# A change to a kernel

A Trainium2 kernel in raw Bass. Each change is traced through the code before it is run; then its result is given, and at the end why.

## The inputs

From the reference program:

~~~python
kernel_name = 'mk_prb_d4_jaxref_r8_3b6b15'
~~~

The reference program's inputs, by name, type and shape:

~~~text
L0_attn_x: float32 [4, 1024, 128]
L0_attn_Wk: float32 [128, 128]
L0_attn_Wv: float32 [128, 128]
L0_attn_Wq: float32 [128, 128]
L0_attn_Wout: float32 [128, 128]
L0_attn_W0: float32 [128, 128]
L0_attn_W1: float32 [128, 128]
L0_attn_Wg_decay: float32 [1, 128]
L0_attn_bg_decay: float32 [1]
L0_attn_Wg_lr: float32 [1, 128]
L0_attn_bg_lr: float32 [1]
L0_attn_Wg_mom: float32 [1, 128]
L0_attn_bg_mom: float32 [1]
L0_ffn_w12: float32 [8, 512, 128]
L0_ffn_w3: float32 [8, 128, 256]
L0_ffn_gate_w: float32 [8, 128]
L1_attn_Wq: float32 [128, 128]
L1_attn_bq: float32 [128]
L1_attn_Wk: float32 [128, 128]
L1_attn_bk: float32 [128]
L1_attn_Wv: float32 [128, 128]
L1_attn_bv: float32 [128]
L1_attn_Wo: float32 [128, 128]
L1_attn_bo: float32 [128]
L1_ffn_w_gate: int32 [384, 128]
L1_ffn_w_up: int32 [384, 128]
L1_ffn_w_down: int32 [128, 384]
L2_attn_ln_g: float32 [128]
L2_attn_ln_b: float32 [128]
L2_attn_mix_w: float32 [128, 1, 3]
L2_attn_mix_b: float32 [128]
L2_attn_Wi: float32 [128, 128]
L2_attn_bi: float32 [128]
L2_attn_Wsin: float32 [128, 32]
L2_attn_bsin: float32 [32]
L2_attn_Wd: float32 [128, 32]
L2_attn_bd: float32 [32]
L2_attn_Wsel: float32 [128, 32]
L2_attn_bsel: float32 [32]
L2_attn_Wso: float32 [32, 128]
L2_attn_bso: float32 [128]
L2_attn_Wg: float32 [128, 128]
L2_attn_bg: float32 [128]
L2_attn_Wout: float32 [128, 128]
L2_attn_bout: float32 [128]
L2_ffn_w_gate: int32 [384, 128]
L2_ffn_w_up: int32 [384, 128]
L2_ffn_w_down: int32 [128, 384]
L3_attn_pos_phases: float32 [2048, 128]
L3_attn_Wpv: float32 [128, 128]
L3_attn_bpv: float32 [128]
L3_attn_Wk: float32 [128, 128]
L3_attn_bk: float32 [128]
L3_attn_Wkv: float32 [128, 128]
L3_attn_bkv: float32 [128]
L3_attn_Wg1: float32 [256, 128]
L3_attn_bg1: float32 [128]
L3_attn_Wg2: float32 [128, 1]
L3_attn_bg2: float32 [1]
L3_attn_Wb1: float32 [128, 64]
L3_attn_bb1: float32 [64]
L3_attn_Wb2: float32 [64, 2]
L3_attn_bb2: float32 [2]
L3_attn_ln_g: float32 [128]
L3_attn_ln_b: float32 [128]
L3_attn_Wo: float32 [128, 128]
L3_attn_bo: float32 [128]
L3_ffn_w_gate: float32 [352, 128]
L3_ffn_w_up: float32 [352, 128]
L3_ffn_w_down: float32 [128, 352]
~~~

## The kernel

This version passes the check below. Parts that the changes do not touch are left out, as marked.

~~~python
import numpy as np
import concourse.bass as bass
from concourse import mybir
from contextlib import ExitStack
D = 128
T = 512
NT = 8
NB = 4
SEQ = 1024
E = 8
EH = 256
FH = 384
# ... lines 13 to 37 left out
def stage(last, names, rounds=1):
    names = names.split()
    plain = [n.rstrip("<>") for n in names]
    early = [i for i, n in enumerate(names) if n.endswith("<")]
    late = [i for i, n in enumerate(names) if n.endswith(">")]
    shift = {p: n.endswith(">") - n.endswith("<") for n, p in zip(names, plain)}
    first = early[0] if early else 0
    base = last + len(names) - first if early else last
    return {"names": plain, "n": len(names), "base": base, "shift": shift, "next": [first],
            "end": base + rounds * len(names) + (late[-1] + 1 if late else 0)}
def step(s, name, then=None):
    i, n = s["names"].index(name), s["n"]
    assert s["next"][0] == i, (name, s["names"][s["next"][0]])
    s["next"][0] = (i + 1) % n if then is None else s["names"].index(then)
    return 1 + (s["next"][0] - i - 1) % n
def done(s, name, t=0):
    return (t + s["shift"][name]) * s["n"] + (s["base"] + 1 + s["names"].index(name))
def free(s, name, t):
    assert s["base"] >= s["n"] * 2
    return done(s, name, t) - s["n"]
START = 60
def build(nc, x_dram, pack_dram, ints_dram, rows_dram, sel_dram, out_dram):
# ... lines 60 to 62 left out
    ctx = ExitStack()
    with ctx:
        def sb(name, shape, dt=f32):
            return ctx.enter_context(nc.sbuf_tensor(name, shape, dt))
        def sem(name):
            return ctx.enter_context(nc.semaphore(name))
        bank = [ctx.enter_context(nc.psum_tensor(f"bank{i}", [128, 512], f32)) for i in range(8)]
        W = sb("W", [128, bounds[-1]])
        IW = sb("IW", [128, 6 * FH], i32)
        ROWS = sb("ROWS", [128, 262])
        SEL = sb("SEL", [128, E * 128], bf16)
        def w(name, a=0, b=None, p=128):
            c, n = at[name]
            return W[0:p, c + a:c + (n if b is None else b)]
        ident, center, mean_col = w("ident"), w("center"), w("mean")
        X = sb("X", [128, NT * T])
        XN = sb("XN", [128, NT * T])
        FW = w("w12", 0, 6 * FH)
        cen = sb("cen", [128, T])
        sq = sb("sq", [128, T])
        nv = sb("nv", [128, 8])
        ny = sb("ny", [128, 8])
        nt = sb("nt", [128, 8])
        xn = [sb("xn0", [128, T]), sb("xn1", [128, T])]
        S = [sb(f"s{i}", [128, T]) for i in range(20)]
# ... lines 88 to 92 left out
        KE = sb("KE", [128, 2, 4, 256])
        KF = sb("KF", [128, 2, 4, 128])
        Q2 = [sb("Q20", [128, T]), sb("Q21", [128, T])]
        KVM = sb("KVM", [128, 3 * 128])
        COS, SIN = w("w3", 0, SEQ), w("w3", SEQ, 2 * SEQ)
        HAL = sb("HAL", [128, SEQ + 2])
        XSH = sb("XSH", [128, SEQ + 1])
        KC = sb("KC", [128, SEQ + 1])
        KS = sb("KS", [128, SEQ + 1])
        QWT = sb("QWT", [128, 2 * QH + 3 * 128])
        QT = w("w12", 6 * FH, 6 * FH + 4 * QH).rearrange("p (a c) -> p a c", a=4)
        QV, QE = (XN[:, i * 4 * QH:(i + 1) * 4 * QH].rearrange("p (a c) -> p a c", a=4) for i in range(2))
        QS = sb("QS", [128, 88])
        QR = sb("QR", [128, 88])
# ... lines 107 to 113 stand in the diff
        def each_tile(names):
            return " ".join(f"{n}.{j}" for j in range(2) for n in names.split())
        def early(names):
            return " ".join(n + "<" for n in names.split())
        ROOT = "n0 n1 n2 n3 n4 n5 n6 n7 n8 n9 n10 n11"
        ROOT2, ROOTG = ROOT.replace("n", "m"), ROOT.replace("n", "g")
        QUANT = "amax scale recip nudge v exp magic sum round out"
        quant = lambda p: " ".join(p + n for n in QUANT.split())
        up = stage(START, "fold")
# ... lines 123 to 130 left out
                                     "g0a g0b g0c w0n w0t fold1 fold2 p1 p2 pick1 pick2 prob hi r1 mid r2 lo identb "
                                     + " ".join(f"p24_{i}" for i in range(NT)))
        half = range(2 * E)
        mp = stage(wp["end"], "u " + " ".join(
            (f"pb{s // 2} " if s % 2 == 0 else "") + f"h{s}" + (f" w{s - 1}" if s else "") for s in half) + " w15", NT)
        ma = stage(wa["end"], "us " + " ".join((f"pb{s // 2} " if s % 2 == 0 else "") + f"sil{s}" for s in half), NT)
        md = stage(wd["end"], " ".join(f"gated{s}" for s in half) + " x", NT)
        ml = stage(START, " ".join(f"weighted{s}" for s in half), NT)
        rp = stage(mp["end"], "qg qu qd")
# ... lines 140 to 149 stand in the diff
        ba = stage(aa["end"], "xs.0 dt.0 dsig.0 st.0 u.0 g.0 sq.0< cens.0< xs.1 dt.1 dsig.1 st.1 u.1 g.1 sq.1< cens.1< "
                   "fs0.0 fs1.0 fs2.0 sq2.0< cens2.0< sq2.1< cens2.1< fs0.1 fs1.1 fs2.1 h.0< c0.0< h.1< c0.1<", NB)
        bd = stage(ad["end"], "drive.0 scan.0 ss.0 drive.1 scan.1 ss.1 fh0.0 " + early(ROOT) + " yu.0 gy.0 bl.0 fh1.0 "
                   "xn.0< fh2.0 xn.1< x.0 fh0.1 yu.1 " + early(ROOT2) + " gy.1 bl.1 fh1.1 xh.0< fh2.1 xh.1< x.1 "
                   "c1.0< c2.0< c1.1< c2.1<", NB)
        bl = stage(al["end"], "xo.0 xo.1", NB)
        cp = stage(bp["end"], "vg bz tc0> tc1> tc2> down> trq gct gcs gu0 gu1 cen< var< spread< gu2 gu3 cen2 var2 spread2 wo "
                              "kv< gin< bh< key< pv< tr<", NT)
        ca = stage(ba["end"], "vgt bwt tq0> tq1> tq2> xqt sq< cens< fs0 fs1 fs2 sq2 cens2 ln fs3 "
# ... lines 159 to 162 left out
        cl = stage(bl["end"], "wc ws rc rs pos tc ts ksum", NT)
        def tile_of(tensor, t):
            return tensor[:, bass.ds(t * T, T)]
        def blk(ap, i):
            return ap[:, i * 128:(i + 1) * 128]
        def centre(pe, P, name, src, then=None):
            pe.matmul(bank[0][:], center, src, start=True, stop=True).then_inc(pe_done, step(P, name, then))
        def variance(pe, P, name, squares, then=None):
            for k, tile in enumerate(squares):
# ... lines 172 to 180 stand in the diff
            pe.wait_ge(dve_done, last)
            centre(pe, P, "cen" + s, src)
            pe.wait_ge(act_done, done(A, "sq" + s, t))
            variance(pe, P, "var" + s, [sq])
            pe.wait_ge(dve_done, done(V, "n11" + s, t))
            spread(pe, P, "spread" + s, 0, then)
        def norm_scalar(act, P, A, t, s="", k="", then=None):
            act.wait_ge(pe_done, done(P, "cen" + k + s, t))
            act.activation(sq[:], bank[0][:], ACT.Square).then_inc(act_done, step(A, "sq" + k + s))
            act.activation(cen[:], bank[0][:], ACT.Copy).then_inc(act_done, step(A, "cens" + k + s, then))
        def root_vector(dve, V, t, src, low, op, s="", r=ROOT, ny=ny, then=None):
# ... lines 192 to 206 left out
        def norm_vector(dve, P, A, V, t, out, name, s="", r=ROOT, k="", then=None):
            dve.wait_ge(pe_done, done(P, "var" + k + s, t))
            root_vector(dve, V, t, bank[1][:, 0:4], 1e-5, ALU.add, s, r)
            dve.wait_ge(pe_done, done(P, "spread" + k + s, t))
            dve.wait_ge(act_done, done(A, "cens" + k + s, t))
            dve.tensor_tensor(out, bank[1][:], cen[:], ALU.mult).then_inc(dve_done, step(V, name + s, then))
        def quantize(dve, V, t, v, n, tmp, scales, recips, out, p, s="", then=None):
# ... lines 214 to 246 left out
        def gradients_tensor(pe):
# ... lines 248 to 253 left out
            def body(t, j, last):
# ... lines 255 to 261 left out
                    centre(pe, gp, "cen", tile_of(X, t + 1))
# ... lines 263 to 297 left out
            centre(pe, gp, "cen", tile_of(X, 0), "var")
# ... lines 299 to 303 left out
        def gradients_scalar(act):
# ... lines 305 to 308 left out
            def body(t, j, last):
                act.wait_ge(pe_done, done(gp, "pre", t))
                act.activation(a1[:], bank[2][:], ACT.Silu).then_inc(act_done, step(ga, "a1", "th" if last else None))
                if not last:
                    act.wait_ge(pe_done, done(gp, "cen", t + 1))
                    act.activation(sq[:], bank[0][:], ACT.Square).then_inc(act_done, step(ga, "sq"))
                act.wait_ge(pe_done, done(gp, "pretok", t))
                act.activation(th[:], bank[3][:], ACT.Tanh, scale=0.5).then_inc(act_done, step(ga, "th"))
                act.activation(a1tok[:], bank[3][:], ACT.Silu).then_inc(act_done, step(ga, "a1tok", "xntok" if last else None))
                if not last:
                    act.activation(cen[:], bank[0][:], ACT.Copy).then_inc(act_done, step(ga, "cens"))
                act.wait_ge(pe_done, done(gp, "xntok", t))
                act.activation(xntok[:], bank[7][:], ACT.Copy).then_inc(act_done, step(ga, "xntok"))
# ... lines 322 to 325 left out
        def gradients_vector(dve):
# ... lines 327 to 332 left out
            def root(t, then=None):
                dve.wait_ge(pe_done, done(gp, "var", t))
                root_vector(dve, gd, t, bank[1][:, 0:4], 1e-5, ALU.add, then=then)
            def product(t, j, then=None):
                dve.wait_ge(pe_done, done(gp, "spread", t))
                dve.wait_ge(act_done, done(ga, "cens", t))
                dve.tensor_tensor(xn[j][:], bank[1][:], cen[:], ALU.mult).then_inc(dve_done, step(gd, "xn", then))
            def save(t, j, then=None):
                dve.wait_ge(dve_done, done(gd, "xn", t))
                dve.tensor_copy(tile_of(XN, t), xn[j][:]).then_inc(dve_done, step(gd, "saved", then))
            def body(t, j, last):
# ... lines 344 to 477 left out
        def before(st, name, s, t, back, n=2 * E):
            return done(st, f"{name}{s - back}", t) if s >= back else free(st, f"{name}{s - back + n}", t)
        def experts_tensor(pe):
            pe.wait_ge(dve_done, done(wd, "p24_7"))
            pe.wait_ge(moe_in, 32)
            with pe.Fori(0, NB) as b:
                for j in range(2):
                    t = b * 2 + j
                    xt = tile_of(XN, t)
                    y = bank[6 + j]
                    def down(s):
# ... lines 489 to 563 left out
        def later_vector(dve):
# ... lines 565 to 587 left out
            dve.tensor_copy(QdT[0:96, 256:384], bank[2][0:96, 256:384]).then_inc(dve_done, step(rd, "qd"))
            dve.memset(HAL[:, 0:1], 0.0).then_inc(dve_done, step(rd, "hal0"))
            dve.memset(HAL[:, SEQ + 1:SEQ + 2], 0.0).then_inc(dve_done, step(rd, "hal1"))
            dve.memset(XSH[:, 0:1], 0.0).then_inc(dve_done, step(rd, "xsh0"))
            dve.memset(KC[:, 0:1], 0.0).then_inc(dve_done, step(rd, "kc0"))
            dve.memset(KS[:, 0:1], 0.0).then_inc(dve_done, step(rd, "ks0"))
            dve.tensor_tensor(smalls[0:64, 16:17], w("l3_Wb2", 0, 1, 64), w("l3_Wb2", 1, 2, 64), ALU.subtract).then_inc(dve_done, step(rd, "wdiff"))
            dve.tensor_scalar(smalls[:, 17:18], w("l2_bg"), 0.5, None, ALU.mult)
            dve.memset(smalls[:, 21:22], 0.5)
            dve.tensor_scalar(Wso4, Wso4, -0.25, None, ALU.mult)
            dve.tensor_scalar(smalls[0:96, 18:19], w("l2_b3", p=96), 0.5, None, ALU.mult)
            dve.tensor_scalar(smalls[:, 19:20], ROWS[:, 3:4], 0.5, None, ALU.mult).then_inc(dve_done, step(rd, "hb"))
# ... lines 600 to 738 stand in the diff
        xs2, dt2, st2 = S[6:8], S[8:10], S[10:12]
        xh2, sig2, ss2 = [S[12], S[18]], Q2, [KE2[:], half_of(XSH, 0)]
        dr2, yu2 = half_of(KS, 0), CT[:]
# ... lines 742 to 751 stand in the diff
                j = int(j)
                second = kind[-1] == "2"
                two = "2" if second else ""
                if kind == "cen" or kind == "cen2":
                    if j:
                        pe.wait_ge(act_done, done(ba, "cens" + two + ".0", b))
                    elif second:
                        pe.wait_ge(act_done, done(ba, "cens.1", b))
                    if second:
                        pe.wait_ge(dve_done, done(bd, f"xn.{j}", b))
                    centre(pe, bp, name, tile_of(XN if second else X, b * 2 + j), then)
                elif kind == "var" or kind == "var2":
                    pe.wait_ge(act_done, done(ba, "sq" + two + ".1", b))
                    variance(pe, bp, name, sq2, then)
                else:
                    if j:
                        pe.wait_ge(dve_done, done(bd, ("xh" if second else "xn") + ".0", b))
                    else:
# ... lines 770 to 786 stand in the diff
                    if j:
                        pe.wait_ge(act_done, done(ba, "g.0", b))
# ... lines 789 to 795 stand in the diff
                    if j == 0:
                        pe.wait_ge(act_done, done(ba, "g.1", b))
                    up(0, s, j, "y" + s)
                    next_norm(("var", "var2")[j])
                    pe.wait_ge(dve_done, done(bd, "ss" + s, b))
                    pe.matmul(bank[5][:], Wso4, ss2[j][low, :], start=True, stop=True).then_inc(pe_done, step(bp, "y" + s))
                    up(1, s, j, "gu2" + s)
                    next_norm(("spread.0", "spread2.0")[j])
                    pe.wait_ge(dve_done, done(bd, "fh0" + s, b))
                    up(2, s, j, "out" + s)
                    next_norm(("spread.1", "spread2.1")[j])
                    pe.wait_ge(dve_done, done(bd, "bl" + s, b))
                    if j:
                        pe.wait_ge(dve_done, done(bd, "x.0", b))
                    pe.matmul(bank[7][:], w("l2_Wout"), bl2[j], start=True, stop=False)\
# ... lines 811 to 821 stand in the diff
            first = "cen.0 cen.1 var spread.0 spread.1 cen2.0 cen2.1 var2 spread2.0 spread2.1 s3.0".split()
            for i in range(10):
                norm(first[i], 0, first[i + 1])
            sequences(pe, body)
        def norm2_tensor(pe, P, A, V, src, t):
            centre(pe, P, "cen2", src)
            pe.wait_ge(act_done, done(A, "sq2", t))
            variance(pe, P, "var2", [sq])
            pe.wait_ge(dve_done, done(V, "m11", t))
            spread(pe, P, "spread2")
        def norm2_scalar(act, P, A, t):
            act.wait_ge(pe_done, done(P, "cen2", t))
# ... lines 834 to 841 left out
        def space_scalar(act):
            def squares(b, k, j, then=None):
                act.wait_ge(pe_done, done(bp, f"cen{k}.{j}", b))
                act.activation(sq2[j], bank[0][:], ACT.Square).then_inc(act_done, step(ba, f"sq{k}.{j}", then and f"cens{k}.{j}"))
                act.activation(cen2[j], bank[0][:], ACT.Copy).then_inc(act_done, step(ba, f"cens{k}.{j}", then))
# ... lines 847 to 854 left out
            def body(b, last):
                for j in range(2):
# ... lines 857 to 861 left out
                    act.wait_ge(act_done, done(ba, "dt" + s, b))
                    act.activation(sig2[j][low, :], dt2[j][low, :], ACT.Identity, bias=smalls[low, 21:22], scale=0.5)\
                       .then_inc(act_done, step(ba, "dsig" + s))
                    act.activation(st2[j][low, :], bank[4][64:96, :], ACT.Tanh, bias=smalls[64:96, 18:19], scale=0.5)\
                       .then_inc(act_done, step(ba, "st" + s))
                    act.wait_ge(pe_done, done(bp, "u" + s, b))
                    act.activation(u2[j][:], bank[2][:], ACT.Tanh, bias=w("l2_bi")).then_inc(act_done, step(ba, "u" + s))
                    act.wait_ge(pe_done, done(bp, "g" + s, b))
                    act.activation(g2[j][:], bank[3][:], ACT.Tanh, bias=smalls[:, 17:18], scale=0.5)\
                       .then_inc(act_done, step(ba, "g" + s, ("xs.1", "fs0.0")[j] if last else None))
                    if not last:
# ... lines 873 to 881 stand in the diff
                if not last:
                    taps(b + 1)
            squares(0, "", 0, "sq.1")
            squares(0, "", 1, "sq2.0")
            squares(0, "2", 0, "sq2.1")
            squares(0, "2", 1, "h.0")
            taps(0, "xs.0")
            sequences(act, body)
        def space_vector(dve):
            def root(b, k, then=None):
                dve.wait_ge(pe_done, done(bp, "var" + k, b))
                root_vector(dve, bd, b, bank[1][:, 0:8], 1e-5, ALU.add, "", ROOT2 if k else ROOT, then=then)
            def product(b, k, j, then=None):
                dve.wait_ge(pe_done, done(bp, f"spread{k}.{j}", b))
                dve.wait_ge(act_done, done(ba, f"cens{k}.{j}", b))
                out = xh2[j][:] if k else tile_of(XN, b * 2 + j)
                dve.tensor_tensor(out, bank[1][:], cen2[j], ALU.mult).then_inc(dve_done, step(bd, ("xh" if k else "xn") + f".{j}", then))
            def taps(b, then=None):
                for j in range(2):
                    tap = lambda k: HAL[:, T * j + k:T * j + k + T]
                    dve.wait_ge(act_done, done(ba, f"c0.{j}", b))
                    dve.scalar_tensor_tensor(MIX[j][:], tap(1), w("l2_mix", 1, 2), MIX[j][:], ALU.mult, ALU.add)\
                       .then_inc(dve_done, step(bd, f"c1.{j}"))
                    dve.wait_ge(dve_done, done(bd, f"c1.{j}", b))
                    dve.wait_ge(act_done, done(ba, "h.1", b))
                    dve.scalar_tensor_tensor(MIX[j][:], tap(2), w("l2_mix", 2, 3), MIX[j][:], ALU.mult, ALU.add)\
# ... lines 908 to 916 stand in the diff
                    if j:
                        dve.wait_ge(dve_done, done(bd, "scan.0", b))
                    dve.scalar_tensor_tensor(dr2[low, :], dt2[j][low, :], 1.0, xs2[j][low, :], ALU.subtract, ALU.mult)\
                       .then_inc(dve_done, step(bd, "drive" + s))
                    dve.wait_ge(dve_done, done(bd, "drive" + s, b))
                    dve.tensor_tensor_scan(STATE[j][low, :], sig2[j][low, :], dr2[low, :], 0.0 if j == 0 else STATE[0][low, T - 1:T],
                                           ALU.mult, ALU.add).then_inc(dve_done, step(bd, "scan" + s))
                    dve.wait_ge(dve_done, done(bd, "scan" + s, b))
                    dve.scalar_tensor_tensor(ss2[j][low, :], st2[j][low, :], 1.0, STATE[j][low, :], ALU.add, ALU.mult)\
                       .then_inc(dve_done, step(bd, "ss" + s))
                for j in range(2):
                    s = f".{j}"
                    xt = tile_of(X, b * 2 + j)
# ... lines 930 to 961 left out
        def space_gpsimd(pool):
            with pool.Fori(0, NB) as b:
                for j in range(2):
                    xt = tile_of(X, b * 2 + j)
# ... lines 966 to 987 left out
        def phase_tensor(pe):
            def norm(t):
                pe.wait_ge(act_done, done(ca, "tq1", t - 2))
                norm_tensor(pe, cp, ca, cd, tile_of(X, t), t, done(cd, "xh", t - 2))
            def project(t, j):
                x_, before_ = XSH[:, shifted(j)], XSH[:, shifted(j, -1)]
# ... lines 994 to 1007 left out
            def down(t, beside=True):
                pe.wait_ge(dve_done, done(cd, "h_out", t))
                for c in range(3):
                    to = (bank[0], bank[1], bank[4])[c]
# ... lines 1012 to 1020 left out
            def body(t, j, first, last):
# ... lines 1022 to 1067 left out
                norm_tensor(pe, cp, ca, cd, tile_of(X, 0), 0, bd["end"], then="kv")
                project(0, 0)
            peeled_rounds(pe, start, body, lambda: down(NT - 1, False))
        def phase_scalar(act):
# ... lines 1072 to 1091 left out
            def body(t, j, first, last):
                def silu(i, then=None):
                    act.wait_ge(pe_done, done(cp, f"gu{i}", t))
                    if i >= 2:
                        act.wait_ge(dve_done, done(cd, f"fh{i - 2}", t))
                    act.activation(fs3[i % 2][:, 0:QH], GB[i % 2][0][:, 0:QH], ACT.Silu).then_inc(act_done, step(ca, f"fs{i}", then))
# ... lines 1098 to 1121 left out
        def phase_vector(dve):
            flat = lambda a: a.rearrange("p a c -> p (a c)")
            def update(t, j):
                xt = tile_of(X, t)
                dve.tensor_tensor(xt, xt, XSH[:, shifted(j)], ALU.add).then_inc(dve_done, step(cd, "xo"))
                dve.wait_ge(dve_done, done(cd, "xo", t))
                dve.wait_ge(pe_done, done(cp, "down", t))
                dve.scalar_tensor_tensor(xt, bank[2][:], w("l3_bo"), xt, ALU.add, ALU.add).then_inc(dve_done, step(cd, "x"))
            def norm(t, j):
                dve.wait_ge(pe_done, done(cp, "tr", t - 1))
                norm_vector(dve, cp, ca, cd, t, XSH[:, shifted(j)], "xn")
            def body(t, j, first, last):
# ... lines 1134 to 1137 left out
                def gated(i):
                    dve.wait_ge(act_done, done(ca, f"fs{i}", t))
                    dve.tensor_tensor(QV[:, i, :], fs3[i % 2][:, 0:QH], GB[i % 2][1][:, 0:QH], ALU.mult)\
                       .then_inc(dve_done, step(cd, f"fh{i}"))
# ... lines 1142 to 1173 left out
                dve.tensor_tensor(bl3[:], bl3[:], bws3[:], ALU.mult).then_inc(dve_done, step(cd, "bd"))
# ... lines 1175 to 1184 left out
        def phase_gpsimd(pool):
            def body(t, j):
# ... lines 1187 to 1329 left out
~~~

## The check

Each version is built for the chip and then run in the instruction-level simulator with its race detector on. The run must end, and the outputs must be finite and agree with the reference within bounds. A version can fail by a data race, a semaphore race, a deadlock, NaN or inf, wrong values, a read of memory that it has not written, or a refusal by the build. The simulator fills memory that was never written with NaN and refuses most reads of bytes that still belong to an earlier tile.

## Change 1, to the kernel above

~~~diff
--- before.py
+++ after.py
@@ -107,7 +107,7 @@
         KE2, CT, bl3, bhs3, qx_tmp = (sb(n, [128, T]) for n in ("KE2", "CT", "bl3", "bhs3", "qx_tmp"))
         STATE = [sb("st0", [128, T]), sb("st1", [128, T])]
         HALFPI = sb("HALFPI", [128, 1])
-        nyg = sb("nyg", [128, 4])
+        nyg = sb("nyg", [128, 8])
         consts_in, x_in, l0_in, moe_in, rest_in, out_stored = (
             sem(n) for n in ("consts_in", "x_in", "l0_in", "moe_in", "rest_in", "out_stored"))
         pe_done, act_done, dve_done, pool_done = (sem(n) for n in ("pe_done", "act_done", "dve_done", "pool_done"))
@@ -140,10 +140,12 @@
         ra = stage(ma["end"], "sin cos")
         rd = stage(md["end"], "deq k0 k1 r0 r1 r2 clip absr " + quant("g_") + " " + quant("u_") + " " + quant("d_")
                    + " qg qu qd hal0 hal1 xsh0 kc0 ks0 wdiff hb hb2 ones")
-        ap = stage(rp["end"], each_tile("cen var spread q k v") + " kvt ks m " + each_tile("ctx z zb gu0 gu1 gu2 down"), NB)
-        aa = stage(ra["end"], each_tile("sq cens qe qr ke") + " " + each_tile("ctx fs0 fs1 fs2"), NB)
-        ad = stage(rd["end"], each_tile(ROOT + " xn qmn kb vb kmn kf") + " kvt ks m "
-                   + each_tile("zr xc xb fh0 fh1 fh2 x"), NB)
+        ap = stage(rp["end"], "q.0 k.0 v.0 q.1 k.1 v.1 cen.0< gu0.0 cen.1< kvt ks gu1.0 z var< m gu2.0 zb.0 ctx.0 spread.0< "
+                   "down.0 spread.1< gu0.1 ctx.1 gu1.1 gu2.1 zb.1 down.1", NB)
+        aa = stage(ra["end"], "qe.0 qr.0 ke.0 qe.1 qr.1 ke.1 sq.0< cens.0< fs0.0 sq.1< cens.1< fs1.0 fs2.0 ctx.0 save.0< "
+                   "fs0.1 ctx.1 fs1.1 save.1< fs2.1", NB)
+        ad = stage(rd["end"], "qmn.0 kb.0 vb.0 kmn.0 qmn.1 kb.1 vb.1 kmn.1 kf.0 kf.1 fh0.0 kvt ks zr " + early(ROOT)
+                   + " m fh1.0 xc.0 xb.0 xn.0< fh2.0 xn.1< x.0 fh0.1 fh1.1 fh2.1 xc.1 xb.1 x.1", NB)
         al = stage(ml["end"], "q.0 q.1", NB)
         bp = stage(ap["end"], "s3.0 u.0 g.0 cen.0< s3.1 u.1 g.1 cen.1< gu0.0 var< y.0 gu1.0 spread.0< gu2.0 spread.1< "
                    "out.0 cen2.0< down.0 cen2.1< gu0.1 var2< y.1 gu1.1 spread2.0< gu2.1 spread2.1< out.1 down.1", NB)
@@ -172,9 +174,9 @@
                 for i in range(4):
                     m = pe.matmul(bank[1][:, 4 * k + i:4 * k + i + 1], blk(tile, i), mean_col, start=True, stop=True)
             m.then_inc(pe_done, step(P, name, then))
-        def spread(pe, P, name, k=0, then=None):
+        def spread(pe, P, name, k=0, then=None, to=bank[1], column=ny):
             for i in range(4):
-                m = pe.matmul(blk(bank[1], i), ny[:, 4 * k + i:4 * k + i + 1].to_broadcast([128, 128]), ident,
+                m = pe.matmul(blk(to, i), column[:, 4 * k + i:4 * k + i + 1].to_broadcast([128, 128]), ident,
                               start=True, stop=True)
             m.then_inc(pe_done, step(P, name, then))
         def norm_tensor(pe, P, A, V, src, t, last, s="", then=None):
@@ -600,139 +602,225 @@
             dve.tensor_scalar(smalls[:, 20:21], ROWS[:, 4:5], ROWS[:, 5:6], 0.5, ALU.subtract, ALU.mult).then_inc(dve_done, step(rd, "hb2"))
             dve.memset(ONES[:], 1.0).then_inc(dve_done, step(rd, "ones"))
         fsil, fh = S[13:15], S[15:18]
-        def ffn_up(pe, P, V, t, layer, c, j, banks, s):
+        def ffn_up(pe, P, layer, c, x_, banks, name, then=None):
             base = (layer - 1) * 3 * FH
-            pe.matmul(banks[0][:], FW[:, base + 128 * c:base + 128 * c + 128], xn[j][:], start=True, stop=True)
-            pe.matmul(banks[1][:], FW[:, base + FH + 128 * c:base + FH + 128 * c + 128], xn[j][:], start=True, stop=True)\
-              .then_inc(pe_done, step(P, f"gu{c}{s}"))
-        def ffn_down(pe, P, V, t, layer, s, start):
+            pe.matmul(banks[0][:], FW[:, base + 128 * c:base + 128 * c + 128], x_, start=True, stop=True)
+            pe.matmul(banks[1][:], FW[:, base + FH + 128 * c:base + FH + 128 * c + 128], x_, start=True, stop=True)\
+              .then_inc(pe_done, step(P, name, then))
+        def ffn_down(pe, P, V, t, layer, s, start, then=None):
             base = (layer - 1) * 3 * FH + 2 * FH
             for c in range(3):
                 pe.wait_ge(dve_done, done(V, f"fh{c}{s}", t))
                 m = pe.matmul(bank[7][:], FW[:, base + 128 * c:base + 128 * c + 128], fh[c][:],
                               start=(start and c == 0), stop=(c == 2))
-            m.then_inc(pe_done, step(P, "down" + s))
-        def ffn_scalar(act, P, A, V, t, c, bank_, s):
+            m.then_inc(pe_done, step(P, "down" + s, then))
+        def ffn_scalar(act, P, A, t, c, gate, s, then=None):
             act.wait_ge(pe_done, done(P, f"gu{c}{s}", t))
-            act.wait_ge(dve_done, done(V, f"fh{c - 2}{s}", t) if c >= 2 else free(V, "x.1", t) if s == ".0" else done(V, "fh2.0", t))
-            act.activation(fsil[c % 2][:], bank_[:], ACT.Silu).then_inc(act_done, step(A, f"fs{c}{s}"))
-        def ffn_vector(dve, A, V, t, c, bank_, s):
+            act.activation(fsil[c % 2][:], gate[:], ACT.Silu).then_inc(act_done, step(A, f"fs{c}{s}", then))
+        def ffn_vector(dve, A, V, t, c, up_, s, then=None):
             dve.wait_ge(act_done, done(A, f"fs{c}{s}", t))
-            dve.tensor_tensor(fh[c][:], fsil[c % 2][:], bank_[:], ALU.mult).then_inc(dve_done, step(V, f"fh{c}{s}"))
-        qmn, qe, qr, kmn, ctxs, xcs = S[0], S[1], S[2], S[3], S[4], S[5]
+            dve.tensor_tensor(fh[c][:], fsil[c % 2][:], up_[:], ALU.mult).then_inc(dve_done, step(V, f"fh{c}{s}", then))
+        def sequences(engine, body):
+            with engine.Fori(0, NB - 1) as b:
+                body(b, False)
+            body(NB - 1, True)
+        qmn, qe, qr, kmn, ctxs, xcs = (S[2 * i:2 * i + 2] for i in range(6))
+        cen1, sq1 = [cen, S[12]], [sq, S[18]]
         kvts, kscol, Ms = KVM[:, 0:128], KVM[:, 256:257], KVM[:, 128:256]
-        F1 = ((bank[4], bank[5]), (bank[6], bank[1]), (bank[4], bank[5]))
+        F1 = ((bank[5], bank[6]), (bank[3], bank[4]), (bank[5], bank[6]))
         def linear_tensor(pe):
-            pe.wait_ge(dve_done, done(rd, "ones"))
-            with pe.Fori(0, NB) as b:
+            def norm(name, b, then=None):
+                if name == "cen.0":
+                    pe.wait_ge(act_done, done(aa, "cens.1", b - 1))
+                elif name == "cen.1":
+                    pe.wait_ge(act_done, done(aa, "cens.0", b))
+                if name == "var":
+                    pe.wait_ge(act_done, done(aa, "sq.1", b))
+                    variance(pe, ap, name, sq1, then)
+                elif name[:3] == "cen":
+                    centre(pe, ap, name, tile_of(X, b * 2 + int(name[-1])), then)
+                else:
+                    pe.wait_ge(dve_done, done(ad, "xn.0" if name == "spread.1" else "n11", b))
+                    spread(pe, ap, name, int(name[-1]), then)
+            def body(b, last):
+                def next_norm(name):
+                    if not last:
+                        norm(name, b + 1)
+                def up(c, j, then=None):
+                    ffn_up(pe, ap, 1, c, tile_of(XN, b * 2 + j), F1[c], f"gu{c}.{j}", then if last else None)
                 for j in range(2):
                     s = f".{j}"
-                    norm_tensor(pe, ap, aa, ad, tile_of(X, b * 2 + j), b,
-                                free(ad, "x.1", b) if j == 0 else done(ad, "kf.0", b), s)
                     pe.wait_ge(dve_done, done(ad, "xn" + s, b))
                     if j:
                         pe.wait_ge(act_done, done(aa, "qr.0", b))
-                        pe.wait_ge(dve_done, done(ad, "vb.0", b))
                     pe.matmul(bank[2][:], w("l1_WqT"), xn[j][:], start=True, stop=True).then_inc(pe_done, step(ap, "q" + s))
+                    pe.wait_ge(dve_done, done(ad, "vb.0", b) if j else done(ad, "xc.1", b - 1))
                     for i in range(4):
                         m = pe.matmul(bank[3 + i // 2][:, 256 * (i % 2):256 * (i % 2) + 256], blk(xn[j], i), w("l1_WkvT"),
                                       start=True, stop=True)
                         if i % 2:
-                            m.then_inc(pe_done, step(ap, "kv"[i // 2] + s))
+                            m.then_inc(pe_done, step(ap, "kv"[i // 2] + s, "gu0.0" if last and j and i == 3 else None))
+                next_norm("cen.0")
+                pe.wait_ge(act_done, done(aa, "save.0", b))
+                up(0, 0, "kvt")
+                next_norm("cen.1")
                 pe.wait_ge(dve_done, done(ad, "kf.1", b))
                 for n in range(8):
-                    m = pe.matmul(bank[5][:, 0:128], KE[:, n // 4, n % 4, 128:256], KF[:, n // 4, n % 4, :],
+                    m = pe.matmul(bank[2][:, 0:128], KE[:, n // 4, n % 4, 128:256], KF[:, n // 4, n % 4, :],
                                   start=(n == 0), stop=(n == 7))
                 m.then_inc(pe_done, step(ap, "kvt"))
                 for n in range(8):
-                    m = pe.matmul(bank[6][:, 0:1], KF[:, n // 4, n % 4, :], w("one"), start=(n == 0), stop=(n == 7))
+                    m = pe.matmul(bank[2][:, 128:129], KF[:, n // 4, n % 4, :], w("one"), start=(n == 0), stop=(n == 7))
                 m.then_inc(pe_done, step(ap, "ks"))
-                pe.wait_ge(dve_done, done(ad, "kvt", b))
-                pe.matmul(bank[7][:, 0:128], kvts, w("l1_WoT"), start=True, stop=True).then_inc(pe_done, step(ap, "m"))
+                up(1, 0)
+                pe.wait_ge(dve_done, done(ad, "ks", b))
+                pe.wait_ge(pool_done, done(al, "q.1", b))
+                for n in range(8):
+                    m = pe.matmul(bank[2][:, 136 + n:137 + n], blk(Q2[n // 4], n % 4), kscol, start=True, stop=True)
+                m.then_inc(pe_done, step(ap, "z", "m" if last else None))
+                next_norm("var")
+                pe.matmul(bank[2][:, 256:384], kvts, w("l1_WoT"), start=True, stop=True).then_inc(pe_done, step(ap, "m"))
                 for j in range(2):
                     s = f".{j}"
-                    pe.wait_ge(dve_done, done(ad, "m", b))
-                    pe.wait_ge(pool_done, done(al, "q" + s, b))
-                    pe.wait_ge(pool_done, done(al, "q.1", b))
                     if j:
+                        up(0, 1)
+                        pe.wait_ge(act_done, done(aa, "ctx.0", b))
+                        pe.matmul(bank[2][:], Ms, Q2[j][:], start=True, stop=True).then_inc(pe_done, step(ap, "ctx" + s))
                         pe.wait_ge(dve_done, done(ad, "xc.0", b))
-                    pe.matmul(bank[2][:], Ms, Q2[j][:], start=True, stop=True).then_inc(pe_done, step(ap, "ctx" + s))
-                    for i in range(4):
-                        m = pe.matmul(bank[3][:, i:i + 1], blk(Q2[j], i), kscol, start=True, stop=True)
-                    m.then_inc(pe_done, step(ap, "z" + s))
-                    pe.wait_ge(dve_done, done(ad, "zr" + s, b))
-                    for i in range(4):
-                        m = pe.matmul(blk(bank[3], i), ny[:, i:i + 1].to_broadcast([128, 128]), ident, start=True, stop=True)
-                    m.then_inc(pe_done, step(ap, "zb" + s))
-                    if j:
-                        pe.wait_ge(dve_done, done(ad, "x.0", b))
-                    for c in range(3):
-                        if c == 2:
-                            pe.wait_ge(dve_done, done(ad, "fh0" + s, b))
-                        ffn_up(pe, ap, ad, b, 1, c, j, F1[c], s)
-                    ffn_down(pe, ap, ad, b, 1, s, True)
+                        up(1, 1)
+                    pe.wait_ge(dve_done, done(ad, "fh0" + s, b))
+                    up(2, j)
+                    pe.wait_ge(dve_done, done(ad, "zr", b))
+                    pe.wait_ge(dve_done, done(ad, "fh1" + s, b))
+                    spread(pe, ap, "zb" + s, j, to=bank[3], column=nyg)
+                    if j == 0:
+                        pe.wait_ge(dve_done, done(ad, "m", b))
+                        pe.matmul(bank[2][:], Ms, Q2[j][:], start=True, stop=True)\
+                          .then_inc(pe_done, step(ap, "ctx" + s, "down.0" if last else None))
+                        next_norm("spread.0")
+                    pe.wait_ge(dve_done, done(ad, "x.0", b) if j else done(ad, "x.1", b - 1))
+                    ffn_down(pe, ap, ad, b, 1, s, True, "gu0.1" if last and not j else None)
+                    if j == 0:
+                        next_norm("spread.1")
+            pe.wait_ge(dve_done, done(rd, "ones"))
+            first = "cen.0 cen.1 var spread.0 spread.1 q.0".split()
+            for i in range(5):
+                norm(first[i], 0, first[i + 1])
+            sequences(pe, body)
         def linear_scalar(act):
-            with act.Fori(0, NB) as b:
+            def squares(b, j, then=None):
+                act.wait_ge(pe_done, done(ap, f"cen.{j}", b))
+                act.activation(sq1[j][:], bank[0][:], ACT.Square).then_inc(act_done, step(aa, f"sq.{j}"))
+                act.activation(cen1[j][:], bank[0][:], ACT.Copy).then_inc(act_done, step(aa, f"cens.{j}", then))
+            def save(b, j, then=None):
+                act.wait_ge(dve_done, done(ad, f"xn.{j}", b))
+                act.activation(tile_of(XN, b * 2 + j), xn[j][:], ACT.Copy).then_inc(act_done, step(aa, f"save.{j}", then))
+            def body(b, last):
+                def silu(c, j, then=None):
+                    ffn_scalar(act, ap, aa, b, c, F1[c][0], f".{j}", then if last else None)
+                def context(j, then=None):
+                    act.wait_ge(pe_done, done(ap, f"ctx.{j}", b))
+                    act.activation(ctxs[j][:], bank[2][:], ACT.Copy).then_inc(act_done, step(aa, f"ctx.{j}", then if last else None))
                 for j in range(2):
                     s = f".{j}"
-                    norm_scalar(act, ap, aa, b, s)
                     act.wait_ge(dve_done, done(ad, "qmn" + s, b))
-                    act.wait_ge(pool_done, free(al, "q.1", b) if j == 0 else done(al, "q.0", b))
-                    act.activation(qe[:], qmn[:], ACT.Exp).then_inc(act_done, step(aa, "qe" + s))
-                    act.activation(qr[:], bank[2][:], ACT.Relu, bias=w("l1_bq")).then_inc(act_done, step(aa, "qr" + s))
+                    act.activation(qe[j][:], qmn[j][:], ACT.Exp).then_inc(act_done, step(aa, "qe" + s))
+                    act.activation(qr[j][:], bank[2][:], ACT.Relu, bias=w("l1_bq")).then_inc(act_done, step(aa, "qr" + s))
                     act.wait_ge(dve_done, done(ad, "kmn" + s, b))
-                    act.activation(kmn[:], kmn[:], ACT.Exp).then_inc(act_done, step(aa, "ke" + s))
+                    act.activation(kmn[j][:], kmn[j][:], ACT.Exp).then_inc(act_done, step(aa, "ke" + s, "fs0.0" if last and j else None))
+                if not last:
+                    squares(b + 1, 0)
+                silu(0, 0, "fs1.0")
+                if not last:
+                    squares(b + 1, 1)
+                silu(1, 0)
+                silu(2, 0)
+                context(0, "fs0.1")
+                if not last:
+                    save(b + 1, 0)
+                silu(0, 1)
+                context(1)
+                silu(1, 1, "fs2.1")
+                if not last:
+                    save(b + 1, 1)
+                silu(2, 1)
+            squares(0, 0, "sq.1")
+            squares(0, 1, "save.0")
+            save(0, 0, "save.1")
+            save(0, 1, "qe.0")
+            sequences(act, body)
+        def linear_vector(dve):
+            def root(b, then=None):
+                dve.wait_ge(pe_done, done(ap, "var", b))
+                root_vector(dve, ad, b, bank[1][:, 0:8], 1e-5, ALU.add, then=then)
+            def product(b, j, then=None):
+                dve.wait_ge(pe_done, done(ap, f"spread.{j}", b))
+                dve.wait_ge(act_done, done(aa, f"cens.{j}", b))
+                dve.tensor_tensor(xn[j][:], bank[1][:], cen1[j][:], ALU.mult).then_inc(dve_done, step(ad, f"xn.{j}", then))
+            def body(b, last):
+                def gated(c, j, then=None):
+                    ffn_vector(dve, aa, ad, b, c, F1[c][1], f".{j}", then if last else None)
+                def attended(j, then=None):
+                    xt = tile_of(X, b * 2 + j)
+                    dve.wait_ge(pe_done, done(ap, f"zb.{j}", b))
+                    dve.wait_ge(act_done, done(aa, f"ctx.{j}", b))
+                    dve.tensor_tensor(xcs[j][:], bank[3][:], ctxs[j][:], ALU.mult).then_inc(dve_done, step(ad, f"xc.{j}"))
+                    dve.wait_ge(dve_done, done(ad, f"xc.{j}", b))
+                    dve.scalar_tensor_tensor(xt, xcs[j][:], w("l1_bo"), xt, ALU.add, ALU.add)\
+                       .then_inc(dve_done, step(ad, f"xb.{j}", then if last else None))
+                def update(j, then=None):
+                    xt = tile_of(X, b * 2 + j)
+                    dve.wait_ge(pe_done, done(ap, f"down.{j}", b))
+                    dve.wait_ge(dve_done, done(ad, f"xb.{j}", b))
+                    dve.tensor_tensor(xt, xt, bank[7][:], ALU.add).then_inc(dve_done, step(ad, f"x.{j}", then if last else None))
+                bkv = ROWS[:, 6:262].unsqueeze(1).to_broadcast([128, 2, 256])
                 for j in range(2):
                     s = f".{j}"
-                    act.wait_ge(pe_done, done(ap, "ctx" + s, b))
-                    act.wait_ge(dve_done, free(ad, "xc.1", b) if j == 0 else done(ad, "xc.0", b))
-                    act.activation(ctxs[:], bank[2][:], ACT.Copy).then_inc(act_done, step(aa, "ctx" + s))
-                    for c in range(3):
-                        ffn_scalar(act, ap, aa, ad, b, c, F1[c][0], s)
-        def linear_vector(dve):
-            with dve.Fori(0, NB) as b:
-                for j in range(2):
-                    s = f".{j}"
-                    norm_vector(dve, ap, aa, ad, b, xn[j][:], "xn", s)
                     dve.wait_ge(pe_done, done(ap, "q" + s, b))
-                    dve.tensor_scalar(qmn[:], bank[2][:], w("l1_bq"), 0.0, ALU.add, ALU.min).then_inc(dve_done, step(ad, "qmn" + s))
-                    bkv = ROWS[:, 6:262].unsqueeze(1).to_broadcast([128, 2, 256])
+                    dve.tensor_scalar(qmn[j][:], bank[2][:], w("l1_bq"), 0.0, ALU.add, ALU.min).then_inc(dve_done, step(ad, "qmn" + s))
                     for h, n in ((0, "kb"), (1, "vb")):
                         dve.wait_ge(pe_done, done(ap, "kv"[h] + s, b))
                         dve.tensor_tensor(KE[:, j, 2 * h:2 * h + 2, :], bank[3 + h][:].rearrange("p (a c) -> p a c", a=2),
                                           bkv, ALU.add).then_inc(dve_done, step(ad, n + s))
                     dve.wait_ge(dve_done, done(ad, "vb" + s, b))
-                    k4 = kmn[:].rearrange("p (a c) -> p a c", a=4)
-                    dve.tensor_scalar(k4, KE[:, j, :, 0:128], 0.0, None, ALU.min).then_inc(dve_done, step(ad, "kmn" + s))
-                    dve.wait_ge(act_done, done(aa, "ke" + s, b))
-                    dve.scalar_tensor_tensor(KF[:, j, :, :], KE[:, j, :, 0:128], 0.0, k4, ALU.max, ALU.add)\
-                       .then_inc(dve_done, step(ad, "kf" + s))
+                    dve.tensor_scalar(kmn[j][:].rearrange("p (a c) -> p a c", a=4), KE[:, j, :, 0:128], 0.0, None, ALU.min)\
+                       .then_inc(dve_done, step(ad, "kmn" + s))
+                for j in range(2):
+                    dve.wait_ge(act_done, done(aa, f"ke.{j}", b))
+                    dve.scalar_tensor_tensor(KF[:, j, :, :], KE[:, j, :, 0:128], 0.0, kmn[j][:].rearrange("p (a c) -> p a c", a=4),
+                                             ALU.max, ALU.add).then_inc(dve_done, step(ad, f"kf.{j}"))
+                gated(0, 0)
                 dve.wait_ge(pe_done, done(ap, "kvt", b))
-                dve.tensor_copy(kvts, bank[5][:, 0:128]).then_inc(dve_done, step(ad, "kvt"))
+                dve.tensor_copy(kvts, bank[2][:, 0:128]).then_inc(dve_done, step(ad, "kvt"))
                 dve.wait_ge(pe_done, done(ap, "ks", b))
-                dve.tensor_scalar(kscol, bank[6][:, 0:1], 1e-6, None, ALU.add).then_inc(dve_done, step(ad, "ks"))
+                dve.tensor_scalar(kscol, bank[2][:, 128:129], 1e-6, None, ALU.add).then_inc(dve_done, step(ad, "ks"))
+                dve.wait_ge(pe_done, done(ap, "z", b))
+                dve.reciprocal(nyg[:], bank[2][:, 136:144]).then_inc(dve_done, step(ad, "zr", "m" if last else None))
+                if not last:
+                    root(b + 1)
                 dve.wait_ge(pe_done, done(ap, "m", b))
-                dve.tensor_copy(Ms, bank[7][:, 0:128]).then_inc(dve_done, step(ad, "m"))
-                for j in range(2):
-                    s = f".{j}"
-                    xt = tile_of(X, b * 2 + j)
-                    dve.wait_ge(pe_done, done(ap, "z" + s, b))
-                    dve.reciprocal(ny[:, 0:4], bank[3][:, 0:4]).then_inc(dve_done, step(ad, "zr" + s))
-                    dve.wait_ge(pe_done, done(ap, "zb" + s, b))
-                    dve.wait_ge(act_done, done(aa, "ctx" + s, b))
-                    dve.tensor_tensor(xcs[:], bank[3][:], ctxs[:], ALU.mult).then_inc(dve_done, step(ad, "xc" + s))
-                    dve.wait_ge(dve_done, done(ad, "xc" + s, b))
-                    dve.scalar_tensor_tensor(xt, xcs[:], w("l1_bo"), xt, ALU.add, ALU.add).then_inc(dve_done, step(ad, "xb" + s))
-                    for c in range(3):
-                        ffn_vector(dve, aa, ad, b, c, F1[c][1], s)
-                    dve.wait_ge(pe_done, done(ap, "down" + s, b))
-                    dve.tensor_tensor(xt, xt, bank[7][:], ALU.add).then_inc(dve_done, step(ad, "x" + s))
+                dve.tensor_copy(Ms, bank[2][:, 256:384]).then_inc(dve_done, step(ad, "m"))
+                gated(1, 0)
+                attended(0, "fh2.0")
+                if not last:
+                    product(b + 1, 0)
+                gated(2, 0, "x.0")
+                if not last:
+                    product(b + 1, 1)
+                update(0)
+                for c in range(3):
+                    gated(c, 1)
+                attended(1)
+                update(1)
+            root(0, then="xn.0")
+            product(0, 0, "xn.1")
+            product(0, 1, "qmn.0")
+            sequences(dve, body)
         def linear_gpsimd(pool):
             with pool.Fori(0, NB) as b:
                 for j in range(2):
                     pool.wait_ge(act_done, done(aa, f"qr.{j}", b))
-                    pool.wait_ge(pe_done, free(ap, "down.1", b))
-                    pool.tensor_tensor(Q2[j][:], qe[:], qr[:], ALU.add).then_inc(pool_done, step(al, f"q.{j}"))
+                    pool.tensor_tensor(Q2[j][:], qe[j][:], qr[j][:], ALU.add).then_inc(pool_done, step(al, f"q.{j}"))
         half_of = lambda a, j: a[:, 1 + T * j:1 + T * j + T]
         MIX = [S[0], S[1]]
         u2, g2 = S[2:4], S[4:6]
@@ -742,10 +830,6 @@
         bl2 = [KF[:, j, :, :].rearrange("p a c -> p (a c)") for j in range(2)]
         cen2, sq2 = [cen[:], half_of(KC, 0)], [sq[:], half_of(KC, 1)]
         F2 = ((bank[6], bank[4]), (bank[2], bank[3]), (bank[6], bank[4]))
-        def sequences(engine, body):
-            with engine.Fori(0, NB - 1) as b:
-                body(b, False)
-            body(NB - 1, True)
         def space_tensor(pe):
             def norm(name, b, then=None):
                 kind, j = name.split(".") if "." in name else (name, "0")
@@ -770,17 +854,11 @@
                         pe.wait_ge(dve_done, done(bd, "m11" if second else "n11", b))
                     spread(pe, bp, name, j, then)
             def body(b, last):
-                def after(name, then):
-                    return then if last else None
                 def next_norm(name):
                     if not last:
                         norm(name, b + 1)
                 def up(c, s, j, then=None):
-                    base = 3 * FH
-                    x_ = tile_of(XN, b * 2 + j)
-                    pe.matmul(F2[c][0][:], FW[:, base + 128 * c:base + 128 * c + 128], x_, start=True, stop=True)
-                    pe.matmul(F2[c][1][:], FW[:, base + FH + 128 * c:base + FH + 128 * c + 128], x_, start=True, stop=True)\
-                      .then_inc(pe_done, step(bp, f"gu{c}{s}", after("", then)))
+                    ffn_up(pe, bp, 2, c, tile_of(XN, b * 2 + j), F2[c], f"gu{c}{s}", then if last else None)
                 for j in range(2):
                     s = f".{j}"
                     pe.wait_ge(dve_done, done(bd, "c2" + s, b))
@@ -789,7 +867,7 @@
                     pe.matmul(bank[4][0:96, :], w("l2_W3"), MIX[j][:], start=True, stop=True).then_inc(pe_done, step(bp, "s3" + s))
                     pe.matmul(bank[2][:], w("l2_Wi"), MIX[j][:], start=True, stop=True).then_inc(pe_done, step(bp, "u" + s))
                     pe.matmul(bank[3][:], w("l2_Wg"), MIX[j][:], start=True, stop=True)\
-                      .then_inc(pe_done, step(bp, "g" + s, after("g" + s, ("s3.1", "gu0.0")[j])))
+                      .then_inc(pe_done, step(bp, "g" + s, ("s3.1", "gu0.0")[j] if last else None))
                     next_norm("cen" + s)
                 for j in range(2):
                     s = f".{j}"
@@ -811,11 +889,7 @@
                       .then_inc(pe_done, step(bp, "out" + s, "down.0" if last and not j else None))
                     if j == 0:
                         next_norm("cen2.0")
-                    for c in range(3):
-                        pe.wait_ge(dve_done, done(bd, f"fh{c}{s}", b))
-                        m = pe.matmul(bank[7][:], FW[:, 5 * FH + 128 * c:5 * FH + 128 * c + 128], fh[c][:],
-                                      start=False, stop=(c == 2))
-                    m.then_inc(pe_done, step(bp, "down" + s, "gu0.1" if last and not j else None))
+                    ffn_down(pe, bp, bd, b, 2, s, False, "gu0.1" if last and not j else None)
                     if j == 0:
                         next_norm("cen2.1")
             pe.wait_ge(dve_done, ad["end"])
@@ -873,9 +947,7 @@
                         squares(b + 1, "", j)
                 for j in range(2):
                     for c in range(3):
-                        act.wait_ge(pe_done, done(bp, f"gu{c}.{j}", b))
-                        act.activation(fsil[c % 2][:], F2[c][0][:], ACT.Silu)\
-                           .then_inc(act_done, step(ba, f"fs{c}.{j}", ("fs0.1", "xs.0")[j] if last and c == 2 else None))
+                        ffn_scalar(act, bp, ba, b, c, F2[c][0], f".{j}", ("fs0.1", "xs.0")[j] if last and c == 2 else None)
                     if j == 0 and not last:
                         squares(b + 1, "2", 0)
                         squares(b + 1, "2", 1)
@@ -908,9 +980,7 @@
                        .then_inc(dve_done, step(bd, f"c2.{j}"))
             def body(b, last):
                 def gated(c, s, then=None):
-                    dve.wait_ge(act_done, done(ba, f"fs{c}{s}", b))
-                    dve.tensor_tensor(fh[c][:], fsil[c % 2][:], F2[c][1][:], ALU.mult)\
-                       .then_inc(dve_done, step(bd, f"fh{c}{s}", then if last else None))
+                    ffn_vector(dve, ba, bd, b, c, F2[c][1], s, then if last else None)
                 for j in range(2):
                     s = f".{j}"
                     dve.wait_ge(act_done, done(ba, "st" + s, b))
~~~

### Trace

1. Hunks in order.
- `nyg` grows to [128, 8].
- `ap`, `aa`, `ad` are reordered, with early (`<`) names.
- `spread` gains `to` and `column`.
- `ffn_up` takes `x_`. `ffn_scalar` loses its `dve_done` wait. `sequences` moves up.
- qmn..xcs become pairs over S[0:12]; `cen1` uses S[12], `sq1` uses S[18]; F1 becomes banks (5,6),(3,4),(5,6).
- `linear_tensor`: pipelined norm; kvt, ks, z, m packed into bank 2.
- `linear_scalar`: new `save` writes XN.
- `linear_vector`: reordered.
- `linear_gpsimd` loses `free(ap, "down.1", b)`.
- The space functions call the shared helpers.

2. Do the `step` assertions hold?
- PE body: q.0 k.0 v.0 q.1 k.1 v.1 cen.0 gu0.0 cen.1 kvt ks gu1.0 z var m gu2.0 zb.0 ctx.0 spread.0 down.0 spread.1 gu0.1 ctx.1 gu1.1 gu2.1 zb.1 down.1, which equals `ap`. Last trip skips: v.1→gu0.0, gu0.0→kvt, z→m, ctx.0→down.0, down.0→gu0.1. `up(1, 0)` has then=None. The prologue starts at cen.0, the first early name, and ends at q.0.
- ACT body equals `aa`. Skips: ke.1→fs0.0, fs0.0→fs1.0, ctx.0→fs0.1, fs1.1→fs2.1. Prologue: cens.0→sq.1, cens.1→save.0→save.1→qe.0.
- DVE body equals `ad`. Skips: zr→m, xb.0→fh2.0, fh2.0→x.0. Prologue: n0..n11→xn.0→xn.1→qmn.0.
All three lists match.

3. Do waits for b−1 at b=0 pass? `ap`: n=27, first=6, base=last+21; cen.0 at t=0 is base+7−27=last+1. `aa`: n=20, first=6, base=last+14. `ad`: n=14+12+14=40, first=14, base=last+26.
- `done(aa,"cens.1",-1)` = base+11−40 = last−15, already met.
- `done(ad,"xc.1",-1)`: index 37, base+38−40 = last+24. The prologue's xn.0 (index 30, early) is base+31−40 = last+17, and its jump to xn.1 lifts the counter to last+18. xn.1 (index 32) is last+19, and its jump to qmn.0 adds 1+(0−32−1)%40 = 8, giving last+26. The wait is met after the prologue's xn.1.
- `done(ad,"x.1",-1)` = base, the same point.
A jump adds its whole amount at the named step, so xn.0 goes from last+16 to last+18 and covers last+17. No stall at entry.

4. Is there a wait cycle in a body? PE up to v.1 needs xn.j, qr.0, vb.0, all upstream. gu0.0 needs save.0 from the prior round. kvt needs kf.1, which needs ke.1. z needs DVE ks, which follows fh0.0 (needs fs0.0, needs gu0.0, issued). var needs sq.1, which needs cen.1, issued. zb.0 needs fh1.0, which follows DVE m (PE m issued) and fs1.0 (gu1.0 issued). ctx.0 needs DVE m. spread.0 needs n11. down.0 needs fh2.0, behind xc.0 (ACT ctx.0, after fs2.0) and xn.0 (spread.0 issued). spread.1 needs xn.0. ctx.1 needs ACT ctx.0. gu1.1 needs xc.0. gu2.1 needs fh0.1, behind x.0. zb.1 needs fh1.1, which needs fs1.1. DVE fh2.1 needs fs2.1 behind save.1 (xn.1 done). Every wait points backward; no cycle.

5. Bank 2, access by access. The Trainium skill's PSUM page states that two engines on one bank × quadrant at once collide, even on disjoint columns, and that matmuls complete in program order.
- q.0(b) against ACT ctx.1(b−1): PE zb.1 waited fh1.1, which waited fs1.1, after ctx.1 in ACT's in-order queue. Covered. q.1 waits qr.0, which waited qmn.0. ACT qr.j follows the DVE read qmn.j by its wait.
- kvt waits kf.1 ← ke.1, after qr.1. Covered.
- PE ks: `pe.matmul(bank[2][:, 128:129], ...)` eight times, issued straight after the kvt increment with no wait. DVE: `dve.wait_ge(pe_done, done(ap, "kvt", b))` then `dve.tensor_copy(kvts, bank[2][:, 0:128])`. The copy waits for kvt only. `gated(0, 0)` before it waits fs0.0, which depends on gu0.0, earlier than kvt. So the DVE read of bank 2 columns 0:128 is unordered with the PE writes to column 128 of the same bank, all four quadrants. Before the change these were banks 5 and 6. This is a bank conflict on trip b=0.
- PE m: `pe.matmul(bank[2][:, 256:384], kvts, ...)`; DVE: `dve.reciprocal(nyg[:], bank[2][:, 136:144])` waits z only. Between z and m the PE waits only on sq.1 (ACT); `done(ad,"zr",b)` is waited later, before zb.0. The zr read and the m write are unordered in bank 2, a second conflict.
- z waits DVE ks, closing z against kvt and ks reads. ctx.0 waits DVE m. ctx.1 waits ACT ctx.0.

6. Accumulation bits. kvt completes before ks's `start=True` clears the bank's bits; data stays, so kvt values survive. Each group is closed before the next opens. Values are unaffected by the bits.

7. Banks 3–6. k.0/v.0 wait xc.1(b−1), which follows fh1.1 reading bank 4. gu1.0 into banks 3, 4 follows the kf.1 wait, after vb.1. zb.j waits fh1.j, which waited fs1.j. gu1.1 waits xc.0. gu0.0 against fh2.1(b−1): the xc.1 wait is later in DVE order. gu2.j waits fh0.j. gu0.1 follows down.0's wait on fh2.0. Closed.

8. Banks 0, 1, 7. cen.0(b+1) waits cens.1(b); cen.1 waits cens.0. var(b+1) overwrites bank 1 after the ks wait, long after xn.1(b). spread.0 waits n11; spread.1 waits xn.0. down.j waits the previous x. Ordered.

9. Removed `ffn_scalar` wait. fsil[0] for fs2.j: gu2.j waited fh0.j, which read it. fs0.1 via gu0.1 after fh2.0. fs1.1 via gu1.1 after xc.0, which follows fh1.0. Carried through the PE. In the space layer the inline code had no such wait, so the helper emits the same instructions; its `ffn_down` base is 3FH+2FH = 5FH, unchanged.

10. Removed Pool wait. Q2[j] write at b waits qr.j(b) ← qmn.j ← PE q.j(b), after ctx.1(b−1) by matmul order. qe[j] rewrite at b+1 follows the PE's wait on q.1(b). Closed.

11. xn and XN. xn[j](b+1) is written after spread, after v.1(b) by matmul order. save.j(b) reads precede ACT cens(b+1), which `product` waits on. gu0.1 reads XN tile 2b+1: save.1(b) precedes ke.1(b) on ACT, reached through kf.1. Written before read. `update` gains a wait on xb. ks's read of `kscol` and m's read of `kvts` follow the DVE ks wait. Whether earlier layers finish with XN, S[6:12], S[12] and S[18] rests on left-out lines.

12. Weighing. Counters match, no cycle appears, values are consistent. Two pairs in bank 2 have no ordering on any trip: kvt copy against the ks matmuls (met first, b=0), and zr against m. The columns are disjoint, so the result depends on the check flagging by bank; the skill's rule is to guard by bank, and every other bank-2 pair is so guarded. The forecast is a PSUM bank conflict.

Verdict before the run: it fails with a data race (chance of passing: 30 in 100).

### Result

The version failed with a data race.

~~~text
PsumBankConflict: PSUM bank conflict (core 0): DVE READ(bank2) and the earlier PE WRITE(bank2) both use PSUM bank 2, partitions 0-31, and nothing orders them: the earlier instruction is PE instruction #944 and engine DVE is only synchronized with PE instructions through #936.
Prior Instruction I-1002 :  PE Matmult out=[dt.float32@bank2_set+128:[[512, 128], [1, 1]]] in=[dt.float32@W_set+265:[[11693, 128], [1, 1]], dt.float32@KF_set+896:[[1024, 128], [1, 128]]] start_tensor_calc=False stop_tensor_calc=True tile_size=(128, 128) tile_position=(0, 0)  update:S[pe_done]++1
Current Instruction I-3673 : DVE TensorCopy wait:S[pe_done]>=R[DVE_tmp_3670] out=[dt.float32@KVM_set:[[384, 128], [1, 128]]] in=[dt.float32@bank2_set:[[512, 128], [1, 128]]]  update:S[dve_done]++1
~~~

## Trying a fix

Step 5 found this: PE #944, writing `bank2_set+128` from `KF_set+896`, is the eighth `ks` matmul; DVE's `kvts` copy reached only #936, the last `kvt` matmul. Its second pair, `zr` against `m`, is mended too. Both need waits covering the whole bank.

~~~diff
--- before.py
+++ after.py
@@ -680,4 +680,5 @@
                 m.then_inc(pe_done, step(ap, "z", "m" if last else None))
                 next_norm("var")
+                pe.wait_ge(dve_done, done(ad, "zr", b))
                 pe.matmul(bank[2][:, 256:384], kvts, w("l1_WoT"), start=True, stop=True).then_inc(pe_done, step(ap, "m"))
                 for j in range(2):
@@ -791,5 +792,5 @@
                                              ALU.max, ALU.add).then_inc(dve_done, step(ad, f"kf.{j}"))
                 gated(0, 0)
-                dve.wait_ge(pe_done, done(ap, "kvt", b))
+                dve.wait_ge(pe_done, done(ap, "ks", b))
                 dve.tensor_copy(kvts, bank[2][:, 0:128]).then_inc(dve_done, step(ad, "kvt"))
                 dve.wait_ge(pe_done, done(ap, "ks", b))
~~~

The copy now follows every `ks` matmul, and `z` already waits for DVE `ks`. The `m` matmul follows the reciprocal, which needs only `z`, issued earlier on the PE, so no cycle arises. No increment is added, so the counts hold. The remaining risk is a second fault hidden behind the first, most likely in memory shared with left-out layers; the printed accesses show none. Chance of passing: 85 in 100.

The patched version passed the check.

The run confirms that the `kvts` copy no longer races the `ks` matmuls and that nothing else trips the check; the patched version was not run on a chip. The patch cures the fault, giving up the copy's overlap with `ks` and the reciprocal's with `m`. The `zr` hunk was not tested alone, so its need rests on the code. Two older waits, for `ks` and `zr`, are now redundant.

## Why change 1 failed

The deciding rule is on the Trainium skill's PSUM page: two engines may not use one bank × quadrant at once, even on disjoint columns. Before the change kvt was in bank 5 and ks in bank 6, so the copy needed no wait for ks; z was in bank 3 and m in bank 7, and the PE issued z only after waiting for DVE's copy of m. On a chip, that page reports `PSUM_COLLISION`, status 1004, and mostly wrong data for the reader when the two overlap (not run).

The trace in hindsight. Step 5 decided it, and the result settles step 12's doubt: the check flags by bank despite disjoint columns. Its second pair, `zr` against `m`, was never reported by a run, since the first stopped at the copy; the patched version orders it. One slip, in step 11: "ks's read of `kscol`" is false; the DVE ks step writes `kscol`, and the eight z matmuls read it. The ordering claimed there holds for z. Step 3's counts recompute: n = 27, 20, 40; bases last+21, last+14, last+26. Step 11's reuse of XN and the S tiles rested on left-out lines, as did the n11 jump in step 3 (`root_vector`); the patched version shows no fault there in the simulator.

To carry over. When a change packs several matmul outputs into one PSUM bank, check that each VectorE or ScalarE access is ordered, before or after, with every matmul that writes that bank × quadrant, not only with the group that produced its own columns, and with the other engine's accesses there.
